# Reordering of the per-step VectorE and ScalarE instruction streams in the attention and routing pipeline

A Trainium2 kernel in raw Bass, reviewed for correctness before it was run.

## The reference

~~~python
import numpy as np
import jax
import jax.numpy as jnp
def _softmax(x, axis=-1):
    return jax.nn.softmax(x, axis=axis)
def _gelu(x):
    return jax.nn.gelu(x, approximate=True)
def _silu(x):
    return jax.nn.silu(x)
def _sigmoid(x):
    return jax.nn.sigmoid(x)
def _layernorm(x, axis=-1, eps=1e-05):
    m = jnp.mean(x, axis=axis, keepdims=True)
    v = jnp.var(x, axis=axis, keepdims=True)
    return (x - m) / jnp.sqrt(v + eps)
def _scatter_add(tgt, idx, src, axis=0):
    return tgt.at[idx].add(src)
def _segment_sum(src, seg, n):
    return jax.ops.segment_sum(src, seg, n)
kernel_name = 'mk_adj_ffn_d1_adj_r2_cf4da2'
def setup_inputs(seed: int=0):
    np.random.seed(seed)
    _w = jnp.asarray
    def _rec_inputs():
        import jax
        import jax.numpy as jnp
        _gk = jax.random.key(seed)
        x = -0.000929 + 1 * jax.random.normal(jax.random.fold_in(_gk, 1), (64, 128, 128), jnp.float32)
        _w = (1.0 + jnp.arange(128, dtype=jnp.float32)) ** (-0.5)
        _w = _w / _w.mean()
        _pij = jnp.clip(0.125 * _w[:, None] * _w[None, :], 0.0, 1.0)
        _a = jax.random.uniform(jax.random.fold_in(_gk, 2), (64, 128, 128)) < _pij
        _a = jnp.logical_or(_a, jnp.eye(128, dtype=bool))
        _af = _a.astype(jnp.float32)
        adj = _af
        return (x, adj)
    x, adj = _rec_inputs()
    def _L0_gnn_setup():
        import jax, jax.numpy as jnp
        import numpy as np
        B, N = (1, 2048)
        D_IN, D_OUT, H = (128, 128, 8)
        HD = D_OUT // H
        NEG = -9000000000000000.0
        def _xavier(key, shape):
            lim = np.sqrt(6.0 / (shape[0] + shape[1])).astype(np.float32)
            return jax.random.uniform(key, shape, jnp.float32, -lim, lim)
        key = jax.random.key(seed)
        ks = jax.random.split(key, 8)
        x = jax.random.normal(ks[0], (B, N, D_IN), jnp.float32)
        adj = (jax.random.uniform(ks[1], (B, N, N)) < 0.05).astype(jnp.float32)
        idx = jnp.arange(N)
        adj = adj.at[:, idx, idx].set(1.0)
        Wq = _xavier(ks[2], (D_IN, D_OUT))
        bq = jnp.zeros((D_OUT,), jnp.float32)
        Wk = _xavier(ks[3], (D_IN, D_OUT))
        bk = jnp.zeros((D_OUT,), jnp.float32)
        Wv = _xavier(ks[4], (D_IN, D_OUT))
        bv = jnp.zeros((D_OUT,), jnp.float32)
        Wo = _xavier(ks[5], (D_OUT, D_OUT))
        bo = jnp.zeros((D_OUT,), jnp.float32)
        return dict(x=x, adj=adj, Wq=Wq, bq=bq, Wk=Wk, bk=bk, Wv=Wv, bv=bv, Wo=Wo, bo=bo)
    _L0_gnn_all = _L0_gnn_setup()
    _L0_gnn_in = {k: v for k, v in _L0_gnn_all.items() if k in ('Wq', 'bq', 'Wk', 'bk', 'Wv', 'bv', 'Wo', 'bo')}
    del _L0_gnn_all
    def _L0_ffn_setup():
        import jax, jax.numpy as jnp
        import numpy as np
        D_MODEL = 128
        N_EXPERTS = 16
        HIDDEN = 256
        SCALE = 0.02
        key = jax.random.key(seed)
        ks = jax.random.split(key, 5)
        x = jax.random.normal(ks[0], (4, 4096, D_MODEL), dtype=jnp.float32)
        gate_w = jax.random.normal(ks[1], (D_MODEL, N_EXPERTS), dtype=jnp.float32) * SCALE
        gate_b = jnp.zeros((N_EXPERTS,), dtype=jnp.float32)
        w1 = jax.random.normal(ks[2], (N_EXPERTS, D_MODEL, HIDDEN), dtype=jnp.float32) * SCALE
        w2 = jax.random.normal(ks[3], (N_EXPERTS, D_MODEL, HIDDEN), dtype=jnp.float32) * SCALE
        w3 = jax.random.normal(ks[4], (N_EXPERTS, HIDDEN, D_MODEL), dtype=jnp.float32) * SCALE
        return {'x': x, 'gate_w': gate_w, 'gate_b': gate_b, 'w1': w1, 'w2': w2, 'w3': w3}
    _L0_ffn_all = _L0_ffn_setup()
    _L0_ffn_in = {k: v for k, v in _L0_ffn_all.items() if k in ('gate_w', 'gate_b', 'w1', 'w2', 'w3')}
    del _L0_ffn_all
    return {'x': x, 'adj': adj, 'L0_gnn_Wq': _L0_gnn_in['Wq'], 'L0_gnn_bq': _L0_gnn_in['bq'], 'L0_gnn_Wk': _L0_gnn_in['Wk'], 'L0_gnn_bk': _L0_gnn_in['bk'], 'L0_gnn_Wv': _L0_gnn_in['Wv'], 'L0_gnn_bv': _L0_gnn_in['bv'], 'L0_gnn_Wo': _L0_gnn_in['Wo'], 'L0_gnn_bo': _L0_gnn_in['bo'], 'L0_ffn_gate_w': _L0_ffn_in['gate_w'], 'L0_ffn_gate_b': _L0_ffn_in['gate_b'], 'L0_ffn_w1': _L0_ffn_in['w1'], 'L0_ffn_w2': _L0_ffn_in['w2'], 'L0_ffn_w3': _L0_ffn_in['w3']}
def reference(x, adj, L0_gnn_Wq, L0_gnn_bq, L0_gnn_Wk, L0_gnn_bk, L0_gnn_Wv, L0_gnn_bv, L0_gnn_Wo, L0_gnn_bo, L0_ffn_gate_w, L0_ffn_gate_b, L0_ffn_w1, L0_ffn_w2, L0_ffn_w3):
    import jax
    import jax.numpy as jnp
    def _L0_gnn_ref(x, adj, Wq, bq, Wk, bk, Wv, bv, Wo, bo):
        import jax, jax.numpy as jnp
        import numpy as np
        B, N = (1, 2048)
        D_IN, D_OUT, H = (128, 128, 8)
        HD = D_OUT // H
        NEG = -9000000000000000.0
        def _xavier(key, shape):
            lim = np.sqrt(6.0 / (shape[0] + shape[1])).astype(np.float32)
            return jax.random.uniform(key, shape, jnp.float32, -lim, lim)
        b, n, _ = x.shape
        def split_heads(t):
            return t.reshape(b, n, H, HD).transpose(0, 2, 1, 3)
        q = split_heads(x @ Wq + bq)
        k = split_heads(x @ Wk + bk)
        v = split_heads(x @ Wv + bv)
        scores = jnp.einsum('bhqd,bhkd->bhqk', q, k) / np.float32(np.sqrt(HD))
        scores = jnp.where(adj[:, None, :, :] > 0, scores, jnp.float32(NEG))
        attn = jax.nn.softmax(scores, axis=-1)
        out = jnp.einsum('bhqk,bhkd->bhqd', attn, v)
        out = out.transpose(0, 2, 1, 3).reshape(b, n, D_OUT)
        return out @ Wo + bo
    def _L0_ffn_ref(x, gate_w, gate_b, w1, w2, w3):
        import jax, jax.numpy as jnp
        import numpy as np
        D_MODEL = 128
        N_EXPERTS = 16
        HIDDEN = 256
        SCALE = 0.02
        n_experts = w1.shape[0]
        logits = jnp.einsum('bsd,de->bse', x, gate_w) + gate_b
        probs = jax.nn.softmax(logits, axis=-1)
        top_probs, top_idx = jax.lax.top_k(probs, 2)
        top_probs = top_probs / jnp.sum(top_probs, axis=-1, keepdims=True)
        dispatch = jnp.sum(jax.nn.one_hot(top_idx, n_experts, dtype=x.dtype) * top_probs[..., None], axis=-2)
        h1 = jnp.einsum('bsd,edh->bseh', x, w1)
        h2 = jnp.einsum('bsd,edh->bseh', x, w2)
        hidden = jax.nn.silu(h1) * h2
        expert_out = jnp.einsum('bseh,eho->bseo', hidden, w3)
        return jnp.einsum('bseo,bse->bso', expert_out, dispatch)
    x = x + _L0_gnn_ref(_layernorm(x, axis=-1), adj, L0_gnn_Wq, L0_gnn_bq, L0_gnn_Wk, L0_gnn_bk, L0_gnn_Wv, L0_gnn_bv, L0_gnn_Wo, L0_gnn_bo)
    x = x + _L0_ffn_ref(_layernorm(x, axis=-1), L0_ffn_gate_w, L0_ffn_gate_b, L0_ffn_w1, L0_ffn_w2, L0_ffn_w3)
    return x
_drawn_inputs = setup_inputs
def setup_inputs(seed=0):
    import zlib
    import numpy as np
    out = dict(_drawn_inputs(seed))
    spreads = {'L0_gnn_bq': (0.0, 0.295),
     'L0_gnn_bk': (0.0, 0.8),
     'L0_gnn_bv': (0.0, 0.1),
     'L0_gnn_bo': (0.0, 0.1),
     'L0_ffn_gate_b': (0.0, 0.8)}
    factors = {'L0_ffn_gate_w': 8.0, 'L0_ffn_w1': 8.0, 'L0_ffn_w2': 8.0, 'L0_ffn_w3': 8.0}
    for name, (base, spread) in spreads.items():
        noise = np.random.default_rng([zlib.crc32(name.encode()), seed]).standard_normal(out[name].shape)
        drawn = base * np.exp(spread * noise) if base else spread * noise
        out[name] = jnp.asarray(drawn.astype(out[name].dtype))
    for name, factor in factors.items():
        out[name] = (out[name] * factor).astype(out[name].dtype)
    return out
~~~

## The kernel before

This version passed the check below.

Parts that the change does not touch are left out, as marked.

~~~python
from contextlib import ExitStack
import concourse.bass as bass
from concourse import mybir
F32 = mybir.dt.float32
F32R = mybir.dt.float32r
BF16 = mybir.dt.bfloat16
I32 = mybir.dt.int32
U32 = mybir.dt.uint32
ALU = mybir.AluOpType
ACT = mybir.ActivationFunctionType
AX = mybir.AxisListType
P = 128
EPS = 1e-5
NEG = -9000000000000000.0
QUAD = 4
def static(v):
    return isinstance(v, int)
def wait(eng, sem, count):
    if not static(count) or count > 0:
        eng.wait_ge(sem, count)
def graph_attention_moe(nc, x, adj, wq, bq, wk, bk, wv, bv, wo, bo, gate_w, gate_b, w1, w2, w3, out):
    G, N, D = x.shape
    E, _, HID = w1.shape
    HEADS = 8
    HD = D // HEADS
    assert N == P and D == P and HID == 2 * P and HD == 16 and G % QUAD == 0
    QSCALE = float(HD) ** -0.5
    TOKENS = G * N
    TOPK = 2
    REGION = TOKENS + P
    ROW = D + 2
    NT_MAX = TOPK * TOKENS // P + E - 1
    RING = 16
    NT = -(-NT_MAX // RING) * RING
    FILL_ROW = E * REGION
    UP, DOWN = 2 * HID, 2 * D
    CHUNK = 4
    PAIRS = 8
    LAG = 4
    TILE_LOOP = RING + LAG
    NCHUNK = G // CHUNK
    X_FIRST = min(3 * CHUNK, G)
    STATS, APPLY, XT, QKV = 5, 4, 3, 2
    T_FIRST = -STATS
    T_LOOP = 18
    T_LOOP_END = T_LOOP + (G - STATS - T_LOOP) // QUAD * QUAD
    T_LAST = G - QUAD + 14
    assert T_LOOP_END > T_LOOP
    PIECE = E * UP // 64
    SPLIT_FIRST = X_FIRST - 2
    SPLIT_STEPS = T_LOOP_END - SPLIT_FIRST + (E * UP - (T_LOOP_END - SPLIT_FIRST) * PIECE) // (2 * PIECE)
    assert E * UP == G * N and UP == 2 * DOWN and SPLIT_FIRST < T_LOOP and SPLIT_FIRST + SPLIT_STEPS < T_LAST
    assert (T_LOOP_END - SPLIT_FIRST) % 2 == 0
    xs = nc.dram_tensor("slots", (E * REGION + P, ROW), F32, kind="Internal").ap()
    ys = nc.dram_tensor("expert_rows", (TOPK * TOKENS, D), F32, kind="Internal").ap()
    with ExitStack() as ctx:
        def sb(name, shape, dt=F32):
            return ctx.enter_context(nc.sbuf_tensor(name, shape, dt))
        def sem(name):
            return ctx.enter_context(nc.semaphore(name))
        bank = [ctx.enter_context(nc.psum_tensor(f"bank{i}", [P, 512], F32)) for i in range(8)]
        score_bank, pt_bank, misc_bank = bank[0:4], bank[4:6], bank[6:8]
        with ExitStack() as first_use:
            adj_all = first_use.enter_context(nc.sbuf_tensor("adj_all", [P, G * N], F32))
            w12_sb = first_use.enter_context(nc.sbuf_tensor("w12_sb", [P, E * UP], F32))
# ... lines 66 to 117 left out
        s = {n: sem(n) for n in (
# ... lines 119 to 127 left out
            "rank_psum", "place_done", "free_done", "place_hot_done", "slot_done", "gap_den_done", "gate1_done",
            "gates_done", "rows_made", "row_data", "dest_done",
            "counts_done", "free_i_done", "counts_psum", "nt_a", "nt_i", "nt_f", "upto_psum", "upto_done", "jump_done",
            "passed_done", "table_psum", "table_f", "table_done", "regions_filled",
# ... lines 132 to 139 left out
        def wait_apart(eng, semaphore, count):
            if static(count) and count <= 0:
                return
            eng.wait_ge(semaphore, count)
            eng.sem_inc(s["apart"], 1)
        def cols(tensor, g, width=D):
            return tensor[:, g * width:(g + 1) * width] if static(g) else tensor[:, bass.ds(g * width, width)]
        def kept_at(g):
            return x2n_kept[:, g % 16, :] if static(g) else x2n_kept[:, bass.ds(g % 16, 1), :].squeeze(1)
        def live(g):
            return not static(g) or 0 <= g < G
        def upto(count, most=G):
            return min(count, most) if static(count) else count
        def run_steps(eng, step):
            for t in range(T_FIRST, T_LOOP):
                step(t, t % QUAD)
            with eng.Fori(T_LOOP, T_LOOP_END - QUAD + 1, QUAD) as t:
# ... lines 157 to 171 left out
        def piece_of(t):
            i = t - SPLIT_FIRST
            if not static(i):
                return bass.ds(i * PIECE, PIECE)
            late = max(t - T_LOOP_END, 0)
            first = (i + late) * PIECE
            return slice(first, first + (2 if t >= T_LOOP_END else 1) * PIECE) if 0 <= i < SPLIT_STEPS else None
        SCATTER_STEPS = {3: (11, (0,)), 0: (12, (1,)), 1: (13, (2,)), 2: (14, (3,))}
        def quad_of(t, offset):
            if static(t):
                q = (t - offset) // QUAD
                return q if 0 <= q < G // QUAD else None
            return t
        def quad_count(t, offset, each=1):
            if static(t):
                return each * ((t - offset) // QUAD + 1)
# ... lines 188 to 190 left out
        def _(sp):
            x_v = x.rearrange("g n d -> n g d")
            adj_v = adj.rearrange("g n m -> n g m")
            xa = x_all[:, :].rearrange("p (g d) -> p g d", d=D)
            aa = adj_all[:, :].rearrange("p (g d) -> p g d", d=N)
            sp.dma_start(xa[:, 0:X_FIRST, :], x_v[:, 0:X_FIRST, :]).then_inc(s["x_first_loaded"], 16)
# ... lines 197 to 225 left out
            def load_tile(t, u, first_lap):
                if not first_lap:
                    wait_apart(sp, tile_scattered[u], t - u)
                row = sp.value_load(row_at[0:1, bass.ds(t, 1)], min_val=0, max_val=FILL_ROW)
# ... lines 230 to 248 left out
        def _(pool):
# ... lines 250 to 258 left out
            g_.memset(fill[:, :], 0.0)
            g_.memset(mean_var[:, :, :, :], 1.0)
            g_.iota(expert_iota[:, :], [[1, E]], base=0, channel_multiplier=0, allow_small_or_imprecise_dtypes=True)
            g_.iota(region_base[:, :], [[REGION // P, E]], base=0, channel_multiplier=0,
# ... lines 263 to 274 left out
            g_.iota(fill[:, D + 1:D + 2].bitcast(I32), [[1, 1]], base=TOPK * TOKENS, channel_multiplier=1)
            g_.tensor_scalar(region_base[:, :], region_base[:, :], float(P), None, ALU.mult)
            g_.affine_select(out=head_of[:, :], in_=head_of[:, :], compare_op=ALU.is_ge, fill=0.0, base=0,
                             pattern=[[-HD, HEADS]], channel_multiplier=1).then_inc(s["const_zeroed"], 1)
# ... lines 279 to 282 left out
            def step(t, k):
                if live(t + STATS) or live(t - 2):
# ... lines 285 to 287 left out
                    if live(t - 2):
                        wait_apart(pool, s["mv2_done"], t - 1)
                    g_.tensor_scalar(var_eps[:, b, :], mean_var[:, b, :, 1], EPS, None, ALU.add
                                     ).then_inc(s["eps_done"], 1)
                    wait_apart(pool, s["eps_done"], t - T_FIRST + 1)
                    g_.tensor_tensor(rstd[:, b, :], var_eps[:, b, :], neg_half[:, :], ALU.pow
                                     ).then_inc(s["rstd_done"], 1)
                g = t + XT
                if live(g):
                    pool.wait_ge(s["xn_done"], g + 1)
                    g_.tensor_tensor(cols(x_all, g), cols(x_all, g), bo_bc[:, :], ALU.add).then_inc(s["x_bo_done"], 1)
                offset, us = SCATTER_STEPS[k]
                if k in (3, 1) and quad_of(t, offset) is not None:
                    q, half = quad_count(t, offset), slice(0, 2) if k == 3 else slice(2, 4)
                    made = (t - 9) // 2
                    if k == 3:
                        pool.wait_ge(s["gates_done"], q)
                        pool.wait_ge(s["slot_done"], q)
                        wait_apart(pool, s["dest_done"], quad_count(t, offset + QUAD))
                    for u in range(half.start, half.stop):
                        wait_apart(pool, scattered[u], quad_count(t, offset + QUAD, 16 * TOPK))
                    g_.tensor_copy(rows[:, half, :, D], gates[:, half, :])
                    g_.tensor_copy(rows[:, half, :, D + 1].bitcast(I32), dest[:, half, :])
                    g_.tensor_copy(slot_out[:, half, :], slot[:, half, :]).then_inc(s["rows_made"], 1)
                    wait_apart(pool, s["rows_made"], made)
                    if k == 1:
                        g_.tensor_scalar(dest[:, :, :], dest[:, :, :], float(QUAD * P * TOPK), None, ALU.add
                                         ).then_inc(s["dest_done"], 1)
                if quad_of(t, offset) is not None:
                    for u in us:
                        g = t - offset + u if static(t) else t + (u - offset)
                        wait_apart(pool, s["row_data"], g + 1)
                        for c in range(TOPK):
                            g_.indirect_dma_start(
                                out=xs, out_offset=bass.IndirectOffsetOnAxis(ap=slot_out[:, u, c:c + 1], axis=0),
                                in_=rows[:, u, c, :], in_offset=None,
                                bounds_check=FILL_ROW - 1, oob_is_err=False).then_inc(scattered[u], 16)
            run_steps(pool, step)
            def scatter_tile(t, u):
                wait_apart(pool, s["tile_out_done"], t + 1)
                g_.indirect_dma_start(
                    out=ys, out_offset=bass.IndirectOffsetOnAxis(ap=tile_in[:, u, D + 1:D + 2].bitcast(I32), axis=0),
                    in_=tile_out[:, u, :], in_offset=None,
                    bounds_check=TOPK * TOKENS - 1, oob_is_err=False).then_inc(tile_scattered[u], 16)
            with pool.Fori(0, NT - RING + 1, RING) as t:
# ... lines 333 to 335 left out
        def _(dve):
            v = nc.vector
            dve.wait_ge(s["const_made"], 1)
            v.memset(q_pairs[:, :, :, :], 0.0)
            v.tensor_reduce(parity[:, :], head_of[:, :].rearrange("p (j a) -> p a j", a=2), AX.X, ALU.add
                            ).then_inc(s["parity_done"], 1)
            v.tensor_scalar(neg_ident[:, :], ident[:, :], NEG, None, ALU.mult)
            v.tensor_copy(next_free[:, :], region_base[:, :])
            dve.wait_ge(s["small_loaded"], 16 * 10)
            dve.wait_ge(s["parity_done"], 1)
            v.tensor_scalar(bk_parity[:, :], parity[:, :], bqkv[:, 1:2], None, ALU.mult)
            v.tensor_copy(bv_cols[:, :], bqkv[:, 2:3].to_broadcast([P, P]))
            v.tensor_scalar(bq_scaled[:, :], bqkv[:, 0:1], QSCALE, None, ALU.mult).then_inc(s["const_dve"], 1)
            dve.wait_ge(s["bias_psum"], 1)
            v.tensor_tensor(bo_bc[:, :], misc_bank[0][:, 0:D], bo_bc[:, :], ALU.add).then_inc(s["bias_done"], 1)
            dve.wait_ge(s["x_first_loaded"], 16)
            def mark_absent(first, last):
                v.tensor_scalar(no_edge[:, first * N:last * N], adj_all[:, first * N:last * N], 0.0, None, ALU.is_le
                                ).then_inc(s["mask_done"], 1)
            def route_top2(t, k):
# ... lines 356 to 359 left out
                if k == 3:
                    if quad_of(t, 11) is not None:
                        dve.wait_ge(s["gap_exp_done"], quad_count(t, 11))
                    v.tensor_tensor(gap[:, :], top_val[:, :, 1], top_val[:, :, 0], ALU.subtract
                                    ).then_inc(s["gap_done"], 1)
            def route_onehot(t):
                dve.wait_ge(s["top_idx_done"], t - 4)
                v.tensor_copy(top_f[:, :].rearrange("p (u c) -> p u c", c=TOPK), top_idx[:, :, 0:TOPK]
                              ).then_inc(s["top_f_done"], 1)
                dve.wait_ge(s["top_f_done"], quad_count(t, 8))
                v.tensor_tensor(onehot[:, :, :, :].rearrange("p u c e -> p (u c) e"),
                                expert_iota[:, :].unsqueeze(1).to_broadcast([P, QUAD * TOPK, E]),
                                top_f[:, :].unsqueeze(2).to_broadcast([P, QUAD * TOPK, E]), ALU.is_equal
                                ).then_inc(s["onehot_done"], 1)
                dve.wait_ge(s["onehot_done"], quad_count(t, 8))
                v.tensor_tensor(chosen[:, :, :], onehot[:, :, 0, :], onehot[:, :, 1, :], ALU.add
                                ).then_inc(s["chosen_done"], 1)
            def route_places(t, misc):
                q = quad_count(t, 10)
                rank = misc[:, 256:256 + (QUAD + 1) * E].rearrange("p (u e) -> p u e", e=E)
                dve.wait_ge(s["rank_psum"], q)
                wait(dve, s["free_done"], quad_count(t, 10 + QUAD))
                v.tensor_tensor(place[:, :, :], rank[:, 0:QUAD, :],
                                next_free[:, :].unsqueeze(1).to_broadcast([P, QUAD, E]), ALU.add
# ... lines 384 to 386 left out
            def route_slots(t):
                q = quad_count(t, 11)
                for c in range(TOPK):
                    hot = v.tensor_tensor(place_hot[:, :, c, :], onehot[:, :, c, :], place[:, :, :], ALU.mult)
                hot.then_inc(s["place_hot_done"], 1)
                dve.wait_ge(s["place_hot_done"], q)
                wait(dve, s["rows_made"], quad_count(t, 11 + QUAD, 2))
                with nc.allow_low_precision(reason="whole numbers below 2^24, exact in float32 and int32"):
                    v.tensor_reduce(slot[:, :, :].rearrange("p u c -> p (u c)"),
                                    place_hot[:, :, :, :].rearrange("p u c e -> p (u c) e"), AX.X, ALU.add
                                    ).then_inc(s["slot_done"], 1)
            def route_gates(t):
                q = quad_count(t, 9)
                wait(dve, s["rows_made"], quad_count(t, 9 + QUAD, 2))
                dve.wait_ge(s["gap_exp_done"], q)
                v.tensor_scalar(gap_den[:, :], gap_exp[:, :], 1.0, None, ALU.add).then_inc(s["gap_den_done"], 1)
                dve.wait_ge(s["gap_den_done"], q)
                v.reciprocal(gates[:, :, 0], gap_den[:, :]).then_inc(s["gate1_done"], 1)
                dve.wait_ge(s["gate1_done"], q)
                v.tensor_tensor(gates[:, :, 1], gates[:, :, 0], gap_exp[:, :], ALU.mult).then_inc(s["gates_done"], 1)
            def split_lo(t):
                piece = piece_of(t)
                dve.wait_ge(s["w12_hi_done"], t - SPLIT_FIRST + 1)
                v.tensor_tensor(w12_lo[:, piece], w12_sb[:, piece], w12_hi[:, piece].bitcast(F32), ALU.subtract
                                ).then_inc(s["w12_lo_done"], 1)
            def step(t, k):
                m0, m1 = misc_bank[k % 2], misc_bank[(k + 1) % 2]
                if static(t) and t == X_FIRST - STATS:
                    dve.wait_ge(s["x_rest_loaded"], 16)
                if static(t) and t == -2:
                    dve.wait_ge(s["adj_first_loaded"], 16)
                    mark_absent(0, X_FIRST)
                if static(t) and t == X_FIRST - 2:
                    dve.wait_ge(s["adj_rest_loaded"], 16)
                    mark_absent(X_FIRST, G)
                def row_max(h):
                    dve.wait_ge(s["score_psum"], 2 * t + h + 1)
                    v.tensor_reduce(neg_max[:, k % 2, 4 * h:4 * h + 4],
                                    score_bank[2 * (k % 2) + h][:, :].rearrange("p (a n) -> p a n", a=4),
                                    AX.X, ALU.max, negate=True).then_inc(s["max_done"], 1)
                if live(t):
                    row_max(0)
                g = t - 1
                if live(g):
                    dve.wait_ge(s["pt_psum"], 2 * g + 1)
                    wait(dve, s["pv_psum"], 2 * (g - 1) + 1)
                    v.tensor_copy(probsT[:, 0:4, :], pt_bank[0][:, :].rearrange("p (h n) -> p h n", h=4)
                                  ).then_inc(s["pt0_done"], 1)
                g = t + APPLY
                if live(g):
                    b = (k + APPLY) % 2
                    dve.wait_ge(s["rstd_done"], t - T_FIRST)
                    wait(dve, s["xT_psum"], g - 1)
                    v.tensor_scalar(xn[:, b, :], cols(x_all, g), mean_var[:, b, 0, 0:1], rstd[:, b, 0:1],
                                    ALU.subtract, ALU.mult).then_inc(s["xn_done"], 1)
                g = t - 2
                if live(g):
                    dve.wait_ge(s["wo_psum"], g + 1)
                    dve.wait_ge(s["x_bo_done"], g + 1)
                    v.tensor_tensor(cols(x_all, g), m0[:, 0:D], cols(x_all, g), ALU.add).then_inc(s["x2_done"], 1)
                g = t + STATS
                if live(g):
                    b = (k + STATS) % 2
                    v.bn_stats(stats[:, 0, :], cols(x_all, g)).then_inc(s["stats1_done"], 1)
                if live(t - 2):
                    wait_apart(dve, s["x2_done"], t - 1)
                    v.bn_stats(stats[:, 1, :], cols(x_all, t - 2)).then_inc(s["stats2_done"], 1)
                if live(g):
                    wait_apart(dve, s["stats1_done"], g + 1)
                    v.bn_aggr(mean_var[:, b, 0, :], stats[:, 0, :]).then_inc(s["mv1_done"], 1)
                g = t - 2
                if live(g):
                    wait_apart(dve, s["stats2_done"], g + 1)
                    v.bn_aggr(mean_var[:, (k + 1) % 2, 1, :], stats[:, 1, :]).then_inc(s["mv2_done"], 1)
                if live(t):
                    row_max(1)
                g = t - 4
                if live(g):
                    dve.wait_ge(s["logit_psum"], g + 1)
                    wait(dve, s["x2T_psum"], upto(t - 2))
                    v.tensor_tensor(logits[:, k, :], m1[:, P:P + E], gb_bc[:, :], ALU.add).then_inc(s["logit_done"], 1)
                g = t - 3
                if live(g):
                    dve.wait_ge(s["x2T_psum"], g + 1)
                    v.tensor_copy(x2T[:, :], m1[:, 0:P]).then_inc(s["x2T_done"], 1)
                g = t + 1
                if live(g):
                    b = (k + 1) % 2
                    dve.wait_ge(s["qkv_done"], g + 1)
                    for j in range(4):
                        rows32 = slice(32 * j, 32 * j + 32)
                        spread = v.tensor_copy(q_pairs[rows32, b, j, :], qT[rows32, b, :])
                    spread.then_inc(s["q_spread"], 1)
                if k == 0 and quad_of(t, 8) is not None:
                    route_onehot(t)
                if live(t - 4):
                    route_top2(t, k)
                if k == 1 and quad_of(t, 9) is not None:
                    route_gates(t)
                if k == 3 and quad_of(t, 11) is not None:
                    route_slots(t)
                if live(t - 1):
                    dve.wait_ge(s["pv_psum"], 2 * t)
                if k == 2 and quad_of(t, 10) is not None:
                    route_places(t, m0)
                g = t - 1
                if live(g):
                    o_ps = m0[:, 0:HEADS * (HD + 1)].rearrange("p (h d) -> p h d", h=HEADS)
                    v.reciprocal(recip_sum[:, :], o_ps[:, :, HD]).then_inc(s["recip_done"], 1)
                    dve.wait_ge(s["recip_done"], g + 1)
                    wait(dve, s["oT_psum"], g)
                    v.tensor_tensor(o_norm[:, :].rearrange("p (h d) -> p h d", h=HEADS), o_ps[:, :, 0:HD],
                                    recip_sum[:, :].unsqueeze(2).to_broadcast([P, HEADS, HD]), ALU.mult
                                    ).then_inc(s["o_done"], 1)
                g = t - 2
                if live(g):
                    b = (k + 1) % 2
                    dve.wait_ge(s["rstd_done"], t - T_FIRST + 1)
                    wait(dve, s["x2T_psum"], g - 3)
                    wait(dve, s["x2n_kept"], g - 3)
                    v.tensor_scalar(x2n[:, (k + 2) % 4, :], cols(x_all, g), mean_var[:, b, 1, 0:1], rstd[:, b, 1:2],
                                    ALU.subtract, ALU.mult).then_inc(s["x2n_done"], 1)
                if piece_of(t - 1) is not None:
                    split_lo(t - 1)
            run_steps(dve, step)
            dve.wait_ge(s["free_done"], G // QUAD)
            v.tensor_copy(next_free_i[:, :], next_free[:, :]).then_inc(s["free_i_done"], 1)
            v.tensor_tensor(counts[:, :], next_free[:, :], region_base[:, :], ALU.subtract).then_inc(s["counts_done"], 1)
            dve.wait_ge(s["counts_psum"], 1)
            v.tensor_scalar(ntiles_a[:, :], misc_bank[0][0:E, 0:1], float(P - 1), None, ALU.add).then_inc(s["nt_a"], 1)
            dve.wait_ge(s["nt_a"], 1)
            v.tensor_scalar(ntiles_i[:, :], ntiles_a[:, :], P.bit_length() - 1, None, ALU.arith_shift_right
                            ).then_inc(s["nt_i"], 1)
            dve.wait_ge(s["nt_i"], 1)
            v.tensor_copy(ntiles[:, :], ntiles_i[:, :]).then_inc(s["nt_f"], 1)
            dve.wait_ge(s["nt_f"], 1)
            v.tensor_scalar(jump[:, :], ntiles[:, :], -float(P), float(REGION), ALU.mult, ALU.add
                            ).then_inc(s["jump_done"], 1)
            dve.wait_ge(s["upto_psum"], 1)
            v.tensor_copy(tiles_upto[:, :], misc_bank[1][0:E, 0:1]).then_inc(s["upto_done"], 1)
            dve.wait_ge(s["upto_done"], 1)
            v.tensor_scalar(passed[:, :], tile_iota[:, :], tiles_upto[:, :], None, ALU.is_ge
                            ).then_inc(s["passed_done"], 1)
            dve.wait_ge(s["table_psum"], 1)
            v.tensor_scalar(expert_f[:, :], misc_bank[0][0:1, 0:NT], float(E - 1), None, ALU.min)
            v.tensor_tensor(row_f[:, :], misc_bank[1][0:1, 0:NT], tile_row0[:, :], ALU.add).then_inc(s["table_f"], 1)
            dve.wait_ge(s["table_f"], 1)
            v.tensor_scalar(w_at[:, :], expert_f[:, :], float(DOWN), None, ALU.mult).then_inc(s["table_done"], 1)
            v.tensor_scalar(row_at[:, :], row_f[:, :], float(FILL_ROW), None, ALU.min).then_inc(s["table_done"], 1)
            def tile_step(t, k):
                g = t + 1
                if not static(g) or 0 <= g < NT:
                    b = (k + 1) % 2
                    dve.wait_ge(s["tile_T_hi_done"], g + 1)
                    wait(dve, s["gemm1_psum"], g - 1)
                    v.tensor_tensor(tile_T_lo[:, b, :], bank[6 + b][:, 0:P], tile_T_hi[:, b, :].bitcast(F32),
                                    ALU.subtract).then_inc(s["tile_T_lo_done"], 1)
                if not static(t) or 0 <= t < NT:
                    b = k % 2
                    dve.wait_ge(s["silu_done"], t + 1)
                    wait(dve, s["hT_psum"], t - 1)
                    v.tensor_tensor(hidden[:, b, :], silu[:, b, :], bank[b][:, HID:2 * HID], ALU.mult
                                    ).then_inc(s["hidden_done"], 1)
                g = t - 1
                if not static(g) or 0 <= g < NT:
                    b = (k + 1) % 2
                    dve.wait_ge(s["hT_psum"], g + 1)
                    wait(dve, s["gemm2_psum"], g - 1)
                    v.tensor_copy(hiddenT[:, b, :], bank[2 + b][:, 0:HID]).then_inc(s["hT_done"], 1)
            run_tiles(dve, tile_step)
            for c in range(NCHUNK):
                xc = x_all[:, c * CHUNK * D:(c + 1) * CHUNK * D].rearrange("p (g d) -> p g d", d=D)
                dve.wait_ge(pair_loaded[c % PAIRS], 16 * (c // PAIRS + 1))
                v.tensor_tensor(pair_sum[:, c % 2], pair_rows[:, c % PAIRS, :, 0:D], pair_rows[:, c % PAIRS, :, D:2 * D],
                                ALU.add).then_inc(s["table_f"], 1)
                dve.wait_ge(s["table_f"], c + 2)
                v.tensor_tensor(xc, xc, pair_sum[:, c % 2], ALU.add).then_inc(s["out_done"], 1)
        @block.scalar
        def _(act):
            a = nc.scalar
            act.wait_ge(s["const_dve"], 1)
            def step(t, k):
                m0, m1 = misc_bank[k % 2], misc_bank[(k + 1) % 2]
                def exps(h):
                    act.wait_ge(s["max_done"], 2 * t + h + 1)
                    wait(act, s["pt_psum"], 2 * (t - 2) + h + 1)
                    for i in range(4):
                        head = 4 * h + i
                        ex = a.activation(probs[:, k % 2, head, :], score_bank[2 * (k % 2) + h][:, i * P:(i + 1) * P],
                                          ACT.Exp, bias=neg_max[:, k % 2, head:head + 1])
                    ex.then_inc(s["exp_done"], 1)
                g = t - 2
                if live(g):
                    act.wait_ge(s["oT_psum"], g + 1)
                    a.copy(o_T[:, :], m1[:, 0:P]).then_inc(s["oT_done"], 1)
                if live(t):
                    exps(0)
                g = t - 1
                if live(g):
                    act.wait_ge(s["pt_psum"], 2 * g + 2)
                    wait(act, s["pv_psum"], 2 * (g - 1) + 2)
                    a.copy(probsT[:, 4:8, :], pt_bank[1][:, :].rearrange("p (h n) -> p h n", h=4)
                           ).then_inc(s["pt1_done"], 1)
                g = t + XT
                if live(g):
                    act.wait_ge(s["xT_psum"], g + 1)
                    wait(act, s["qkv_psum"], g - 1)
                    a.copy(xnT[:, (k + XT) % 2, :], m1[:, 0:P]).then_inc(s["xnT_done"], 1)
                if live(t):
                    exps(1)
                g = t - 3
                if live(g):
                    act.wait_ge(s["x2n_done"], g + 1)
                    a.copy(kept_at(g), x2n[:, (k + 1) % 4, :]).then_inc(s["x2n_kept"], 1)
                offset, us = SCATTER_STEPS[k]
                if quad_of(t, offset) is not None:
                    for u in us:
                        g = t - offset + u if static(t) else t + (u - offset)
                        act.wait_ge(s["x2n_kept"], g + 1)
                        if not static(g) or g >= QUAD:
                            act.wait_ge(scattered[u], quad_count(t, offset + QUAD, 16 * TOPK))
                        a.copy(rows[:, u, :, 0:D], kept_at(g).unsqueeze(1).to_broadcast([P, TOPK, D])
                               ).then_inc(s["row_data"], 1)
                if k == 1 and quad_of(t, 9) is not None:
                    q = quad_count(t, 9)
                    act.wait_ge(s["gap_done"], q)
                    wait(act, s["gates_done"], quad_count(t, 9 + QUAD))
                    a.activation(gap_exp[:, :], gap[:, :], ACT.Exp).then_inc(s["gap_exp_done"], 1)
                piece = piece_of(t)
                if piece is not None:
                    if static(t) and t == SPLIT_FIRST:
                        act.wait_ge(s["experts_loaded"], 16 * 4)
                        act.wait_ge(s["mask_done"], 2)
                    a.copy(w12_hi[:, piece], w12_sb[:, piece]).then_inc(s["w12_hi_done"], 1)
                g = t + QKV
                if live(g):
                    b = (k + QKV) % 2
                    act.wait_ge(s["qkv_psum"], g + 1)
                    wait(act, s["score_psum"], 2 * (g - 2) + 2)
                    for par in range(2):
                        a.activation(k_parity[:, b, par, :], m1[:, P:2 * P], ACT.Identity,
                                     bias=bk_parity[:, par:par + 1], scale=parity[:, par:par + 1])
                    a.activation(qT[:, b, :], m1[:, 0:P], ACT.Identity, bias=bq_scaled[:, :], scale=QSCALE)
                    wait(act, s["pv_psum"], 2 * (g - 4) + 2)
                    a.copy(v_aug[:, (k + QKV) % 4, :, 0:HD], m1[:, 2 * P:3 * P].rearrange("p (h d) -> p h d", h=HEADS)
                           ).then_inc(s["qkv_done"], 1)
            run_steps(act, step)
            def tile_step(t, k):
                g = t + 1
                if not static(g) or 0 <= g < NT:
                    b = (k + 1) % 2
                    act.wait_ge(s["tile_T_psum"], g + 1)
                    wait(act, s["gemm1_psum"], g - 1)
                    a.copy(tile_T_hi[:, b, :], bank[6 + b][:, 0:P]).then_inc(s["tile_T_hi_done"], 1)
                if not static(t) or 0 <= t < NT:
                    b = k % 2
                    act.wait_ge(s["gemm1_psum"], t + 1)
                    wait(act, s["hidden_done"], t - 1)
                    a.activation(silu[:, b, :], bank[b][:, 0:HID], ACT.Silu).then_inc(s["silu_done"], 1)
                g = t - 3
                if not static(g) or 0 <= g < NT:
                    u = (k - 3) % RING
                    act.wait_ge(s["gemm2_psum"], g + 1)
                    if not static(g) or g >= RING:
                        act.wait_ge(tile_scattered[u], g - u)
                    a.activation(tile_out[:, u, :], bank[4 + (k + 1) % 2][:, 0:D], ACT.Copy,
                                 scale=tile_in[:, u, D:D + 1]).then_inc(s["tile_out_done"], 1)
            act.wait_ge(s["gates_done"], G // QUAD)
            a.activation(gap_exp[:, :], gap[:, :], ACT.Silu)
            run_tiles(act, tile_step)
        @block.tensor
        def _(pe):
# ... lines 659 to 662 left out
            def step(t, k):
                m0, m1 = misc_bank[k % 2], misc_bank[(k + 1) % 2]
                def score_masks(h):
                    wait(pe, s["exp_done"], 2 * (t - 2) + h + 1)
                    mm(score_bank[2 * (k % 2) + h][:, :].rearrange("p (a n) -> p a n", a=4), neg_ident[:, :],
                       cols(no_edge, t).unsqueeze(1).to_broadcast([P, 4, P]), start=True, stop=False)
                def score_pair(j):
                    h = j // 2
                    last = mm(score_bank[2 * (k % 2) + h][:, 2 * (j % 2) * P:2 * (j % 2 + 1) * P],
                              q_pairs[:, k % 2, j, :], k_parity[:, k % 2, :, :].rearrange("p a n -> p (a n)"),
                              start=False, stop=(j % 2 == 1))
                    if j % 2 == 1:
# ... lines 675 to 689 left out
                if live(t):
                    pe.wait_ge(s["q_spread"], t + 1)
                    if static(t):
                        pe.wait_ge(s["mask_done"], 1 if t < X_FIRST else 2)
# ... lines 694 to 704 left out
                if live(g):
                    pe.wait_ge(s["oT_done"], g + 1)
                    pe.wait_ge(s["qkv_done"], upto(t + 2))
                    if static(t):
                        wait(pe, s["x2T_done"], upto(t - 3))
# ... lines 710 to 713 left out
                if live(g):
                    pe.wait_ge(s["xn_done"], g + 1)
                    wait(pe, s["oT_done"], t - 1)
                    if static(t):
                        wait(pe, s["qkv_done"], t + 1)
                    tr(m1[:, 0:P], xn[:, (k + XT) % 2, :], ident[:, :]).then_inc(s["xT_psum"], 1)
                if live(t):
                    score_masks(1)
                    score_pair(2)
                if live(t - 1):
                    wait(pe, s["x2_done"], t - 1)
                    pe.wait_ge(s["qkv_done"], upto(t + 2))
                    weigh_values(0)
                if live(t):
                    score_pair(3)
                if k == 2 and quad_of(t, 10) is not None:
                    pe.wait_ge(s["chosen_done"], quad_count(t, 10))
                    pe.wait_ge(s["x2_done"], upto(t - 1))
                    if static(t):
                        pe.wait_ge(s["logit_done"], upto(t - 4))
                        pe.wait_ge(s["x2T_done"], upto(t - 3))
                    for u in range(QUAD + 1):
# ... lines 736 to 738 left out
                        for w in range(u):
                            last = mm(at, ones_bf[:, :], chosen[:, w, :], start=(u == QUAD and w == 0), stop=(w == u - 1))
                    last.then_inc(s["rank_psum"], 1)
                if live(t - 4) or live(t - 3):
# ... lines 743 to 779 left out
            def load_columns(t):
                count = min(LAG + RING, NT - (t - LAG)) if static(t) else LAG + RING
                at = slice(t - LAG, t - LAG + count) if static(t) else bass.ds(t - LAG, count)
                pe.load(column_regs[0:count], w_at[0:1, at])
            def columns(i):
                return pe.snap(column_regs[i], min_val=0, max_val=(E - 1) * DOWN)
            def due(g):
                return not static(g) or 0 <= g < NT
            pe.wait_ge(s["w12_lo_done"], SPLIT_STEPS)
            def tile_step(t, k):
                i = (k - TILE_LOOP) % RING + LAG
                if static(t) and t < TILE_LOOP:
                    i = t
                    if t == 0:
# ... lines 794 to 832 left out
_INS = ["x", "adj", "L0_gnn_Wq", "L0_gnn_bq", "L0_gnn_Wk", "L0_gnn_bk", "L0_gnn_Wv", "L0_gnn_bv", "L0_gnn_Wo",
        "L0_gnn_bo", "L0_ffn_gate_w", "L0_ffn_gate_b", "L0_ffn_w1", "L0_ffn_w2", "L0_ffn_w3"]
def kernel(**inputs):
# ... lines 836 to 840 left out
    for name in _INS:
        a = np.ascontiguousarray(inputs[name])
        arrays[f"in_{name}"] = a
        args.append(nc.dram_tensor(f"in_{name}", a.shape, mybir.dt.from_np(a.dtype), kind="ExternalInput").ap())
    out = nc.dram_tensor("out", arrays["in_x"].shape, F32, kind="ExternalOutput").ap()
# ... lines 846 to 849 left out
~~~

## The change

The change reorders work inside each software-pipelined step so that VectorE and ScalarE issue what TensorE needs next sooner. On VectorE the transposed-probability copy goes ahead of the first row maximum, the residual and statistics chain goes ahead of the normalise step, and the query spread goes ahead of the second row maximum. On ScalarE the two exponential groups move later, so that the PSUM copies and the weight-split piece fill the time spent waiting for row maxima. No buffer, semaphore or count changes.

~~~diff
--- before.py
+++ after.py
@@ -423,61 +423,61 @@
                     dve.wait_ge(s["score_psum"], 2 * t + h + 1)
                     v.tensor_reduce(neg_max[:, k % 2, 4 * h:4 * h + 4],
                                     score_bank[2 * (k % 2) + h][:, :].rearrange("p (a n) -> p a n", a=4),
                                     AX.X, ALU.max, negate=True).then_inc(s["max_done"], 1)
-                if live(t):
-                    row_max(0)
                 g = t - 1
                 if live(g):
                     dve.wait_ge(s["pt_psum"], 2 * g + 1)
                     wait(dve, s["pv_psum"], 2 * (g - 1) + 1)
                     v.tensor_copy(probsT[:, 0:4, :], pt_bank[0][:, :].rearrange("p (h n) -> p h n", h=4)
                                   ).then_inc(s["pt0_done"], 1)
+                if live(t):
+                    row_max(0)
+                g = t - 2
+                if live(g):
+                    dve.wait_ge(s["wo_psum"], g + 1)
+                    dve.wait_ge(s["x_bo_done"], g + 1)
+                    v.tensor_tensor(cols(x_all, g), m0[:, 0:D], cols(x_all, g), ALU.add).then_inc(s["x2_done"], 1)
+                g = t + STATS
+                if live(g):
+                    b = (k + STATS) % 2
+                    v.bn_stats(stats[:, 0, :], cols(x_all, g)).then_inc(s["stats1_done"], 1)
+                if live(t - 2):
+                    wait_apart(dve, s["x2_done"], t - 1)
+                    v.bn_stats(stats[:, 1, :], cols(x_all, t - 2)).then_inc(s["stats2_done"], 1)
+                if live(g):
+                    wait_apart(dve, s["stats1_done"], g + 1)
+                    v.bn_aggr(mean_var[:, b, 0, :], stats[:, 0, :]).then_inc(s["mv1_done"], 1)
+                g = t - 2
+                if live(g):
+                    wait_apart(dve, s["stats2_done"], g + 1)
+                    v.bn_aggr(mean_var[:, (k + 1) % 2, 1, :], stats[:, 1, :]).then_inc(s["mv2_done"], 1)
                 g = t + APPLY
                 if live(g):
                     b = (k + APPLY) % 2
                     dve.wait_ge(s["rstd_done"], t - T_FIRST)
                     wait(dve, s["xT_psum"], g - 1)
                     v.tensor_scalar(xn[:, b, :], cols(x_all, g), mean_var[:, b, 0, 0:1], rstd[:, b, 0:1],
                                     ALU.subtract, ALU.mult).then_inc(s["xn_done"], 1)
-                g = t - 2
-                if live(g):
-                    dve.wait_ge(s["wo_psum"], g + 1)
-                    dve.wait_ge(s["x_bo_done"], g + 1)
-                    v.tensor_tensor(cols(x_all, g), m0[:, 0:D], cols(x_all, g), ALU.add).then_inc(s["x2_done"], 1)
-                g = t + STATS
-                if live(g):
-                    b = (k + STATS) % 2
-                    v.bn_stats(stats[:, 0, :], cols(x_all, g)).then_inc(s["stats1_done"], 1)
-                if live(t - 2):
-                    wait_apart(dve, s["x2_done"], t - 1)
-                    v.bn_stats(stats[:, 1, :], cols(x_all, t - 2)).then_inc(s["stats2_done"], 1)
-                if live(g):
-                    wait_apart(dve, s["stats1_done"], g + 1)
-                    v.bn_aggr(mean_var[:, b, 0, :], stats[:, 0, :]).then_inc(s["mv1_done"], 1)
-                g = t - 2
-                if live(g):
-                    wait_apart(dve, s["stats2_done"], g + 1)
-                    v.bn_aggr(mean_var[:, (k + 1) % 2, 1, :], stats[:, 1, :]).then_inc(s["mv2_done"], 1)
-                if live(t):
-                    row_max(1)
-                g = t - 4
-                if live(g):
-                    dve.wait_ge(s["logit_psum"], g + 1)
-                    wait(dve, s["x2T_psum"], upto(t - 2))
-                    v.tensor_tensor(logits[:, k, :], m1[:, P:P + E], gb_bc[:, :], ALU.add).then_inc(s["logit_done"], 1)
-                g = t - 3
-                if live(g):
-                    dve.wait_ge(s["x2T_psum"], g + 1)
-                    v.tensor_copy(x2T[:, :], m1[:, 0:P]).then_inc(s["x2T_done"], 1)
                 g = t + 1
                 if live(g):
                     b = (k + 1) % 2
                     dve.wait_ge(s["qkv_done"], g + 1)
                     for j in range(4):
                         rows32 = slice(32 * j, 32 * j + 32)
                         spread = v.tensor_copy(q_pairs[rows32, b, j, :], qT[rows32, b, :])
                     spread.then_inc(s["q_spread"], 1)
+                if live(t):
+                    row_max(1)
+                g = t - 4
+                if live(g):
+                    dve.wait_ge(s["logit_psum"], g + 1)
+                    wait(dve, s["x2T_psum"], upto(t - 2))
+                    v.tensor_tensor(logits[:, k, :], m1[:, P:P + E], gb_bc[:, :], ALU.add).then_inc(s["logit_done"], 1)
+                g = t - 3
+                if live(g):
+                    dve.wait_ge(s["x2T_psum"], g + 1)
+                    v.tensor_copy(x2T[:, :], m1[:, 0:P]).then_inc(s["x2T_done"], 1)
                 if k == 0 and quad_of(t, 8) is not None:
                     route_onehot(t)
                 if live(t - 4):
                     route_top2(t, k)
@@ -578,10 +578,8 @@
                 g = t - 2
                 if live(g):
                     act.wait_ge(s["oT_psum"], g + 1)
                     a.copy(o_T[:, :], m1[:, 0:P]).then_inc(s["oT_done"], 1)
-                if live(t):
-                    exps(0)
                 g = t - 1
                 if live(g):
                     act.wait_ge(s["pt_psum"], 2 * g + 2)
                     wait(act, s["pv_psum"], 2 * (g - 1) + 2)
@@ -592,9 +590,9 @@
                     act.wait_ge(s["xT_psum"], g + 1)
                     wait(act, s["qkv_psum"], g - 1)
                     a.copy(xnT[:, (k + XT) % 2, :], m1[:, 0:P]).then_inc(s["xnT_done"], 1)
                 if live(t):
-                    exps(1)
+                    exps(0)
                 g = t - 3
                 if live(g):
                     act.wait_ge(s["x2n_done"], g + 1)
                     a.copy(kept_at(g), x2n[:, (k + 1) % 4, :]).then_inc(s["x2n_kept"], 1)
@@ -606,19 +604,21 @@
                         if not static(g) or g >= QUAD:
                             act.wait_ge(scattered[u], quad_count(t, offset + QUAD, 16 * TOPK))
                         a.copy(rows[:, u, :, 0:D], kept_at(g).unsqueeze(1).to_broadcast([P, TOPK, D])
                                ).then_inc(s["row_data"], 1)
-                if k == 1 and quad_of(t, 9) is not None:
-                    q = quad_count(t, 9)
-                    act.wait_ge(s["gap_done"], q)
-                    wait(act, s["gates_done"], quad_count(t, 9 + QUAD))
-                    a.activation(gap_exp[:, :], gap[:, :], ACT.Exp).then_inc(s["gap_exp_done"], 1)
                 piece = piece_of(t)
                 if piece is not None:
                     if static(t) and t == SPLIT_FIRST:
                         act.wait_ge(s["experts_loaded"], 16 * 4)
                         act.wait_ge(s["mask_done"], 2)
                     a.copy(w12_hi[:, piece], w12_sb[:, piece]).then_inc(s["w12_hi_done"], 1)
+                if live(t):
+                    exps(1)
+                if k == 1 and quad_of(t, 9) is not None:
+                    q = quad_count(t, 9)
+                    act.wait_ge(s["gap_done"], q)
+                    wait(act, s["gates_done"], quad_count(t, 9 + QUAD))
+                    a.activation(gap_exp[:, :], gap[:, :], ACT.Exp).then_inc(s["gap_exp_done"], 1)
                 g = t + QKV
                 if live(g):
                     b = (k + QKV) % 2
                     act.wait_ge(s["qkv_psum"], g + 1)
~~~

## The check

The check is the build for the chip, then a run in the instruction-level simulator with its race detector on. The run must end, and the outputs must be finite and agree with the reference within bounds. The ways it can end:

A. it passes
B. a data race: two accesses to the same memory (SBUF, PSUM or DRAM) that nothing orders, a PSUM bank conflict among them
C. a semaphore race: a wait that different increments can meet, or an increment or clear that is not ordered with a wait and can change what the wait sees
D. deadlock or hang: instructions wait on each other for ever, whether the build finds the cycle, the simulator stops, or the run times out
E. NaN or inf turns up in an output or on the way
F. wrong values: finite, but they differ from the reference by more than the check allows
G. a read of memory that was never written or still holds another tile's data, or an access out of bounds
H. the build refuses the kernel: no space, an operand or instruction that the hardware rules do not allow, or a check of the builder such as low-precision accumulation
I. the chip stops the program with an error

## The review, before the run

The diff changes only program order. The questions are which waits can now form a cycle, and which orderings used to follow from the old order.

**Deadlock.**
- VectorE step t first needs `pt_psum >= 2t-1`. That comes from exponentials of t-1, whose maxima were taken in VectorE step t-1.
- `row_max(0)` needs `score_psum >= 2t+1`, and TensorE gates that on `q_spread >= t+1` from step t-1.
- The normalise step needs `rstd_done >= t+5`, which is Pool step t-1.
- The query spread needs `qkv_done >= t+2`, which is ScalarE step t-1.
- `row_max(1)` needs `score_psum >= 2t+2`. TensorE reaches it after `x2_done >= t-1`, now earlier in the same VectorE step.
- `exps(1)` still precedes `gap_exp`. `route_gates` waits for `gap_exp` after `row_max(1)`, so there is no cycle.
- The wait for `experts_loaded` and `mask_done` at t=10 now precedes `exps(1)`. `mark_absent` runs at the start of VectorE step 10, so this is safe.

**Cross-engine buffers.**
- `q_pairs`: the overwrite for t+1 follows `score_psum >= 2t`, waited in step t-1. Safe.
- `qT` and `k_parity`: ScalarE waits `score_psum >= 2t+2`, and TensorE had waited `q_spread`. Safe.
- `xn`: explicit `xT_psum >= g-1`. Safe.
- `rstd`: Pool rewrites a slot after the next step's `mv1_done` or `mv2_done`, which still follows the normalise step. Safe.
- `mean_var`: VectorE rewrites a slot two steps later, after the normalise step's wait on `rstd_done`. Safe.
- `probs`, `probsT` and `neg_max` keep explicit waits or the `exp_done` to `score_psum` chain. Safe.

**PSUM banks.** Score banks are rewritten after `exp_done`. Misc-bank reads of logits and `x2T` still precede `o_done`. `q_spread` no longer implies `x2T_done`. However, the QKV product overwrites that same region at the end of the previous TensorE step, so its order cannot have come from `q_spread`. Those lines are not shown, so a little doubt stays.

**Semaphore counts.** Every increment keeps its order within its own semaphore. No wait value changes.

**Same-engine hazards on VectorE: the place to trust least.** `stats[:, 0, :]` is a single slot. Each step `bn_stats` writes it and `bn_aggr` reads it. The next step's `bn_stats` overwrites it.

In the old order the normalise step came first. Its `dve.wait_ge(s["rstd_done"], t - T_FIRST)` proved that Pool had seen `mv1_done`, so the previous `bn_aggr` had finished before the overwrite. That wait now comes after the overwrite.

- For t >= 2, the `rstd_done >= t+5` wait before `x2n` in the previous step, or the `recip_done` wait, restores the order.
- From step 0, `score_psum` carries it through `q_spread`.
- In the prologue nothing does. Step -5 issues `bn_stats`, waits `stats1_done >= 1`, then issues `bn_aggr`. Step -4 issues `bn_stats` into the same slot at once.
- The pairs (-4,-3), (-3,-2) and (-2,-1) are the same. `rstd_done` and `xT_psum` in the normalise step reach only earlier steps, and `stats1_done` is signalled before the `bn_aggr` in question.

An in-order engine would most likely give right values here. Whether the detector accepts program order alone for a read followed by a write is the open point. The Trainium skill's VectorE page says a same-engine read-after-write needs a semaphore; it does not settle this direction.

The code hints at strictness. `pair_sum` is double-buffered on one engine, and a `place_done` semaphore exists whose only plausible use is to separate the read of `next_free` from its update. The old version had no uncovered pair of this kind that could be found.

**Numerics, shapes, initialisation.** Unchanged. `mean_var` is preset, and partial-live steps keep their guards.

Chances: A 40, B 50, C 1, D 4, E 1, F 2, G 1, H 1, I 0.

Forecast: B

## The result

The version failed with a data race.

~~~text
RaceCondition: Single-core race (core 0)
WRITE(stats) without proper synchronization with prior op READ(stats) which is DVE instruction #10, but this WRITE is only synchronized with DVE instructions through #9.
Prior Instruction I-1758 : DVE BNStatsAggregate out=[dt.float32@mean_var_set:[[8, 128], [1, 2]]] in=[dt.float32@stats_set:[[12, 128], [1, 6]]]  update:S[mv1_done]++1
Current Instruction I-1759 : DVE BNStats out=[dt.float32@stats_set:[[12, 128], [1, 6]]] in=[dt.float32@x_all_set+128:[[8192, 128], [1, 128]]]  update:S[stats1_done]++1
~~~

## The repair

A later version passed the same check. Against the failing version:

~~~diff
--- before.py
+++ after.py
@@ -434,18 +434,19 @@
                     row_max(0)
                 g = t - 2
                 if live(g):
                     dve.wait_ge(s["wo_psum"], g + 1)
                     dve.wait_ge(s["x_bo_done"], g + 1)
                     v.tensor_tensor(cols(x_all, g), m0[:, 0:D], cols(x_all, g), ALU.add).then_inc(s["x2_done"], 1)
                 g = t + STATS
                 if live(g):
                     b = (k + STATS) % 2
+                    wait_apart(dve, s["mv1_done"], g)
                     v.bn_stats(stats[:, 0, :], cols(x_all, g)).then_inc(s["stats1_done"], 1)
                 if live(t - 2):
                     wait_apart(dve, s["x2_done"], t - 1)
                     v.bn_stats(stats[:, 1, :], cols(x_all, t - 2)).then_inc(s["stats2_done"], 1)
                 if live(g):
                     wait_apart(dve, s["stats1_done"], g + 1)
                     v.bn_aggr(mean_var[:, b, 0, :], stats[:, 0, :]).then_inc(s["mv1_done"], 1)
                 g = t - 2
                 if live(g):
~~~

## Why

**The fault.** `stats[:, 0, :]` is a single slot. Each VectorE step whose `g = t + STATS` is live writes it with `v.bn_stats(stats[:, 0, :], cols(x_all, g))` and reads it with `v.bn_aggr(mean_var[:, b, 0, :], stats[:, 0, :])`. The next such step writes it again. In the first steps of the pipeline the change left no wait that proves that read finished before the next step's write.

**Counting to the message.** VectorE issues eight instructions before the step loop, waits not counted:
- #1 the `q_pairs` memset
- #2 the `parity` reduce
- #3 `neg_ident`
- #4 `next_free`
- #5 `bk_parity`
- #6 `bv_cols`
- #7 `bq_scaled`
- #8 `bo_bc`

`T_FIRST` is -5. In step -5 only the first-layernorm statistics are live, for g = 0: #9 is `bn_stats` and #10 is `bn_aggr`. Before #10 the engine waits for `stats1_done` to reach 1, which proves #9 finished and no more.

In step -4 the first VectorE instruction is `bn_stats` for g = 1. The message agrees: the input is `x_all_set+128`, which is graph 1, and the prior reader is `BNStatsAggregate` into `mean_var_set` at offset 0, which is b = 0. The write is "only synchronized with DVE instructions through #9", while the read it must follow is #10.

**Why the earlier order passed.** There the normalise step of g = 0 stood ahead of the statistics in step -4. It began with `dve.wait_ge(s["rstd_done"], t - T_FIRST)`, which is `rstd_done >= 1`. Pool raises that count in its step -5 from `mean_var`, so it implies that #10 had finished. Pool's wait on `mv1_done` is not among the printed lines; the passing earlier version and Pool's read of `mean_var` point to it. Moving the normalise step below the statistics put this wait after the overwrite. The order had rested on a wait written for `rstd`.

**How far it reaches.** By reading, the step pairs (-5,-4), (-4,-3), (-3,-2) and (-2,-1) are open. From step 0 on, `row_max(0)` comes ahead of the statistics. It waits for `score_psum`, TensorE had waited for `q_spread`, and that was signalled after the previous step's `bn_aggr`. The run stopped at the first pair; reports on the other three are not run. Slot `stats[:, 1, :]` is covered: its `bn_stats` waits on the current step's `x2_done`, from an instruction later than the previous `bn_aggr`.

**The repair.** One line does it: `wait_apart(dve, s["mv1_done"], g)` before the `bn_stats` of slot 0. `mv1_done` rises once per `bn_aggr`, so `mv1_done >= g` means the aggregates of graphs 0 to g-1 have finished. At g = 1 it asks for 1, the completion of #10. At g = 0 `wait_apart` returns at once. The count comes from earlier instructions of the same engine, so the wait closes no cycle. It orders the write after its actual reader, so it is a cure and not a silencing.

The repair keeps the new order. The moves of `row_max`, the `probsT` copy, the query spread, both `exps` groups, `gap_exp` and the weight split have nothing to do with the failure: none of these is live in steps -5 and -4.

**Not settled.** The evidence does not show whether the race alters any value, nor why `wait_apart` also raises `apart`.

## On a chip

No harm on a chip is shown: the fault is a read followed by a write on one in-order engine, and a wrong value would need the later `bn_stats` to write before the earlier `bn_aggr` had taken in its six values per partition. The Trainium skill's VectorE page measures stale data for a same-engine read after a write, and says nothing measured about this direction. So the checker's objection is certain and harm on silicon is open.

## The review in hindsight

The review forecast B and named the buffer, the lost order and the first pair of steps. The deciding step was to ask what the moved wait had also been proving: "In the old order the normalise step came first", and its `rstd_done` wait "proved that Pool had seen `mv1_done`". It then went through the prologue separately from the steady loop, where other waits hide the gap.

Two weaknesses are real. It left open whether the detector accepts program order for a read followed by a write, and so kept 40 for a pass. Its own observation that the old version had no uncovered pair of this kind was evidence for the strict reading and could have weighed more.

It also did not close `stats[:, 1, :]`, which has the same write, read and rewrite pattern. The wait on `x2_done` in front of that `bn_stats` closes it.

## What to carry to other kernels

When a block that begins with a wait is moved down an instruction stream, list every reuse that the wait had been ordering, including reuse on the same engine. For a single-slot buffer, find the wait that proves the last reader finished before the next write; a wait on the producer, here `stats1_done`, does not prove that the reader behind it has finished. Trace the prologue trips one by one, because waits that cover the gap in the steady state may not be live there. The cure here was a wait on the reader's own completion semaphore, at the count that the last reader raises.
